# Two transformer layers with causal and differential attention and expert feed-forward parts

A Trainium2 kernel in raw Bass, and a series of changes to it. Each change is traced through the code, then its result is given.

The kernel takes 2048 tokens in four chunks of 512 and runs them through two layers; every engine walks the same `PROGRAM` list and executes its own branch of each step. The tensor engine puts most results into two PSUM pairs of two banks each, which the steps in `RING` take in turn by `RANK[step] % 2`, and the rest into single banks. `ring_free` makes the tensor engine wait until the earlier holder of a pair has been read. `keys0` fills `inner(c)` with the `la` product and the gate logits, which the vector engine reads, while `inner0` fills its own pair with the products that the scalar engine copies to `yk_of` and `vw_of`. Semaphores order all of this, with counts per chunk taken from `PER` through `at`, and the sync engine's queue moves the inputs, scratch tensors and outputs.

## The inputs

The reference program's inputs, by name, type and shape:

~~~text
L0_attn_in_features: float32 [8, 256, 128]
L0_attn_w_q: float32 [1024, 128]
L0_attn_w_k: float32 [1024, 128]
L0_attn_w_v: float32 [1024, 128]
L0_attn_w_o: float32 [128, 1024]
L0_ffn_wi: float32 [512, 128]
L0_ffn_bi: float32 [512]
L0_ffn_wo: float32 [128, 512]
L0_ffn_bo: float32 [128]
L0_ffn_lora_A: float32 [8, 16, 128]
L0_ffn_lora_B: float32 [8, 512, 16]
L0_ffn_gate_w: float32 [8, 128]
L0_ffn_gate_b: float32 [8]
L1_attn_Wq: float32 [256, 128]
L1_attn_Wk: float32 [256, 128]
L1_attn_Wv: float32 [256, 128]
L1_attn_Wo: float32 [128, 256]
L1_attn_lq1: float32 [16, 8]
L1_attn_lk1: float32 [16, 8]
L1_attn_lq2: float32 [16, 8]
L1_attn_lk2: float32 [16, 8]
L1_attn_rms_scale: float32 [16]
L1_ffn_Wr: float32 [128, 32]
L1_ffn_br: float32 [32]
L1_ffn_Wg_s: float32 [128, 64]
L1_ffn_bg_s: float32 [64]
L1_ffn_Wu_s: float32 [128, 64]
L1_ffn_bu_s: float32 [64]
L1_ffn_Wd_s: float32 [64, 128]
L1_ffn_bd_s: float32 [128]
L1_ffn_Wg: float32 [32, 128, 64]
L1_ffn_bg: float32 [32, 64]
L1_ffn_Wu: float32 [32, 128, 64]
L1_ffn_bu: float32 [32, 64]
L1_ffn_Wd: float32 [32, 64, 128]
L1_ffn_bd: float32 [32, 128]
~~~

## The kernel

This version passes the check below. Parts that the changes do not touch are left out, as marked.

~~~python
from contextlib import ExitStack
import numpy as np
import concourse.bass as bass
from concourse import mybir
ALU = mybir.AluOpType
ACT = mybir.ActivationFunctionType
F32 = mybir.dt.float32
BF16 = mybir.dt.bfloat16
U32 = mybir.dt.uint32
AX = mybir.AxisListType.X
P = 128
D = 128
BATCHES, SEQ = 8, 256
CHUNK = 512
CB = CHUNK // SEQ
TILES = CHUNK // P
CHUNKS = BATCHES * SEQ // CHUNK
EPS = 1e-5
MASKED = -1e30
TWO_ONES = float(np.array([0x3F803F80], np.uint32).view(np.float32)[0])
OT = 1024 // P
E0, R0 = 8, 16
FB = 512 // P
SCALE0 = 1.0 / 32.0
HEADS, DH = 16, 8
HC = 2 * HEADS
DV = 2 * DH
HR = 3
VW1 = 32
SCALE1 = 1.0 / float(np.sqrt(DH))
TERM_PAIRS = 6
TERMS = TERM_PAIRS * DH
TERMS_OF = ((slice(2, 5), slice(0, 6, 5), slice(1, 2)), (slice(0, 3), slice(3, 6, 2), slice(4, 5)))
MROWS = TERMS + 2
KROWS = MROWS + 3
HALF = 64
LAM0 = 0.8
GROUPS = 4
GH = HEADS // GROUPS
GHC = 2 * GH
E1, INNER = 32, 64
PAIRS = E1 // 2
TOPK = 8
QUAD = 32
BLOCKS = SEQ // QUAD
UNITS = 3 * GROUPS
STEPS = PAIRS + 1
FRONT = ("load", "norm0", "scale0", "turn0", "keys0", "router0", "inner0", "scores0", "picks0", "probs0", "hidden0",
         "hidden1", "out0", "back0", "norm1", "scale1", "turn1", "router1", "choose1", "queries1", "keys1", "store", "values1",
         "weights1")
RING = ("turn0", "keys0", "inner0", "scores0", "picks0", "probs0", "hidden0", "hidden1", "out0", "turn1", "router1",
        "queries1", "keys1", "values1", "max", "score", "fin")
BANK4 = ("minus", "values", "weights1", "out1")
def order(text):
    return [tuple(int(x) if x.isdigit() else x for x in token.split("/")) for token in text.split()]
PROGRAM = order("""
# ... lines 57 to 114 left out
TAKERS = [step for step in PROGRAM if step[0] in RING]
USERS4 = [step for step in PROGRAM if step[0] in BANK4]
RANK = {step: n for n, step in enumerate(TAKERS)}
RANK4 = {step: n for n, step in enumerate(USERS4)}
N_WEIGHTS = 11 + 4 + 1 + 4 + P // DV
N_CONSTS = 4
N_MASKS = 10
ROOM_ROWS_IN = 16 * 4
QK_IN = 16 * 2 * 2
MROWS_IN = 16 * 2
N_SETUP_VEC = 6
def build(nc, t):
    with ExitStack() as ctx:
        def sb(name, shape, dt=F32):
            return ctx.enter_context(nc.sbuf_tensor(name, shape, dt))
        def sem(name):
            return ctx.enter_context(nc.semaphore(name))
        pairs = [ctx.enter_context(nc.psum_tensor(f"scores{n}", [P, 2, 512], F32)) for n in range(2)]
        single = [ctx.enter_context(nc.psum_tensor(f"bank{n}", [P, 512], F32)) for n in range(4, 8)]
# ... lines 134 to 137 left out
        identb, mask_q = ident_h[:, 1, :], mask_h[:, 1, :]
        minus_half = sb("minus_half", [P, HC])
        late_key = sb("late_key", [2, SEQ], BF16)
        early_query = sb("early_query", [2, SEQ], BF16)
        iota8 = sb("iota8", [P, E0])
        mt = sb("mt", [P, P])
        vo = sb("vo", [P, P])
        wi_t = sb("wi_t", [P, 512])
        bi = sb("bi", [P, FB])
        wo_t = sb("wo_t", [P, FB, P])
        bo = sb("bo", [P, 1])
        bo2 = sb("bo2", [P, 1])
        lag = sb("lag", [P, E0 * R0 + E0])
        la, gate_w = lag[:, 0:E0 * R0], lag[:, E0 * R0:]
        lb = sb("lb", [P, 512])
        gate_b = sb("gate_b", [P, E0])
        wq1 = sb("wq1", [P, 2 * P])
        wk1 = sb("wk1", [P, 2 * P])
        wv1 = sb("wv1", [P, 2 * P])
        wo1 = sb("wo1", [P, 2, P])
        wo1s = sb("wo1s", [P, 2, P])
        rms_col = sb("rms_col", [P, 1])
# ... lines 160 to 241 left out
        def tiles(name):
            return [r[name].rearrange("p (c d) -> p c d", c=TILES) for r in room_of]
        def halves(name):
            return [r[name].rearrange("p (j t) -> p j t", j=2) for r in room_of]
# ... lines 246 to 279 left out
        s_power = sem("power")
        s_xn0 = sem("xn0")
        s_xnt_ps = sem("xnt_ps")
        s_xnt_sb = sem("xnt_sb")
        s_yk_ps = sem("yk_ps")
        s_yk_sb = sem("yk_sb")
        s_vw_ps = sem("vw_ps")
        s_vw_sb = sem("vw_sb")
        s_s0_ps = sem("s0_ps")
        s_nb0 = sem("nb0")
        s_p0_done = sem("p0_done")
        s_pt_ps = sem("pt_ps")
        s_pt_sb = sem("pt_sb")
        s_att_ps = sem("att_ps")
        s_logits_ps = sem("logits_ps")
        s_lsub = sem("lsub")
        s_lexp_done = sem("lexp_done")
        s_um_done = sem("um_done")
        s_umt_ps = sem("umt_ps")
        s_umt_sb = sem("umt_sb")
        s_inter_ps = [sem("inter_ps_even"), sem("inter_ps_odd")]
        s_inter2_ps = [sem("inter2_ps_even"), sem("inter2_ps_odd")]
# ... lines 302 to 363 left out
        s_out_stored = sem("out_stored")
        s_dve_link = sem("dve_link")
        s_qk_in = [[s_qk_in00, s_qk_in01], [s_qk_in10, s_qk_in11]]
        s_parts_stored = [s_parts_stored0, s_parts_stored1]
        s_wb_in = [s_wb_in0, s_wb_in1]
        s_x_in = [s_x_in0, s_x_in1]
        PER = dict(x_in=16, var0=1, rstd0=1, xn0=TILES, xnt_ps=1, xnt_sb=1, yk_ps=1, yk_sb=1, vw_ps=1, vw_sb=1,
                   s0_ps=CB, nb0=1, p0_done=TILES, pt_ps=CB, pt_sb=CB, att_ps=1, logits_ps=1, lsub=1,
                   lexp_done=1, um_done=2, umt_ps=2, umt_sb=2, inter_ps=FB, inter2_ps=FB, ha_done=FB, hb_done=FB,
                   hsum_done=FB, zt_ps=1, zt_sb=1, z_ps=1, z_read=1, th0_done=TILES, var1=1, rstd1=1, xn1_done=TILES, xnt1_ps=1,
                   xnt1_sb=1, router_ps=1, rl_done=1, rexp_done=1, w_done=1, wt_ps=1, wt_sb=1, wt_stored=16,
                   qk_ps=4, qk_rest=4, part1=4, part2=4, part3=4, parts_stored=16 * 6, v_ps=2, v_sb=2,
                   max_ps=CB * UNITS, nmax_done=CB * UNITS, mp_done=CB, mrow_ps=CB, mrow_sb=CB, mrow_in=CB * MROWS_IN,
                   sc_ps=CB * UNITS, pk_done=CB * UNITS, pk_masked=CB * UNITS, pv_ps=CB * GROUPS,
                   oc_done=CB * GROUPS, osq=CB, ms_done=CB, orms_done=CB,
                   oct_sb=CB, s1_ps=1, s1_read=1, fth_done=1, fg_done=1, fin_ps=1, out_done=1, out_stored=16)
        def at(i, name, k):
            return i * PER[name] + k
        def gates(n):
            return n // STEPS * PAIRS + min(n % STEPS, PAIRS)
        def side(c):
            return int(c == 1)
        def pair_of(step):
            if step[0] == "back0":
                return RANK["out0", step[1]] % 2
            return RANK[step] % 2
        def inner(c):
            return pairs[pair_of(("keys0", c))][:, :, :].rearrange("p n (k s) -> p (n k) s", s=2 * P)
        def group(c, b, g):
            return (c * CB + b) * GROUPS + g
        def unit(c, b, g, u):
            return 3 * group(c, b, g) + u
        def ring_free(pe, step):
            if RANK[step] < 2:
# ... lines 398 to 400 left out
                pe.wait_ge(s_nmax_done, unit(c, *rest) + 1)
            elif kind == "score":
                pe.wait_ge(s_pk_done, unit(c, *rest) + 1)
            elif kind == "turn0":
                pe.wait_ge(s_xnt_sb, at(c, "xnt_sb", 1))
            elif kind == "keys0":
                pe.wait_ge(s_um_done, at(c, "um_done", 2))
            elif kind == "inner0":
                pe.wait_ge(s_yk_sb, at(c, "yk_sb", 1))
                pe.wait_ge(s_vw_sb, at(c, "vw_sb", 1))
            elif kind == "scores0":
                pe.wait_ge(s_p0_done, at(c, "p0_done", TILES))
            elif kind == "picks0":
                pe.wait_ge(s_umt_sb, at(c, "umt_sb", 2))
            elif kind == "probs0":
                pe.wait_ge(s_pt_sb, at(c, "pt_sb", CB))
            elif kind == "hidden0":
                pe.wait_ge(s_hb_done[c % 2], at(c // 2, "hb_done", 2))
# ... lines 419 to 434 left out
        def bank4_free(pe, step):
            if RANK4[step] < 1:
                return
            kind, c, *rest = USERS4[RANK4[step] - 1]
            if kind == "minus":
                pe.wait_ge(s_mrow_sb, at(c, "mrow_sb", rest[0] + 1))
            elif kind == "values":
                pe.wait_ge(s_oc_done, group(c, *rest) + 1)
            elif kind == "weights1":
                pe.wait_ge(s_wt_sb, at(c, "wt_sb", 1))
            elif kind == "out1":
                pe.wait_ge(s_s1_read, at(c, "s1_read", 1))
# ... lines 447 to 449 left out
        def _(sp):
            def steps(program):
                for step in program:
                    kind, c, *rest = step
                    if kind == "load":
                        if c >= 2:
                            sp.wait_ge(s_var1, at(2 * (c - 2), "var1", 1))
                        sp.dma_start(x_of[side(c)], t["x"][c]).then_inc(s_x_in[c % 2], 16)
                    elif kind == "store":
                        for n in range(2):
                            for a in range(3):
                                done, name = ((s_part1, "part1"), (s_part2, "part2"), (s_part3, "part3"))[a]
                                terms = TERMS_OF[n][a]
                                for f in range(2):
                                    sp.wait_ge(done, at(c, name, 2 * n + f + 1))
                                    dst = t["parts_dram"][c, n, f * 2 * GH:(f + 1) * 2 * GH].rearrange("h m d w t -> (h m d) w t")
                                    src = parts[:, a, 2 * n + f, :].unsqueeze(1)
                                    sp.dma_start(dst[:, terms, :], src.to_broadcast([P, len(range(TERM_PAIRS)[terms]), CHUNK])).then_inc(
                                        s_parts_stored[f], 16)
                    elif kind == "fetch":
                        b = rest[0]
                        for f in range(2):
                            heads = slice(f * 2 * GH, (f + 1) * 2 * GH)
                            sp.wait_ge(s_parts_stored[f], at(c, "parts_stored", 16 * 6))
                            if c:
                                sp.wait_ge(s_sc_ps, unit(c - 1, b, 2 * f + 1, 2) + 1)
                            else:
                                sp.wait_ge(s_rooms, 3)
                            for n, dst in enumerate((qa, ka)):
                                for m in range(2):
                                    src = t["parts_dram"][c, n, heads, m].rearrange("h d w t -> (d w) h t")
                                    sp.dma_start(dst[m * HALF:m * HALF + TERMS, b, heads, :],
                                                 src[:, :, b * SEQ:(b + 1) * SEQ]).then_inc(s_qk_in[b][f], 16)
                    elif kind == "minus":
                        b = rest[0]
                        sp.wait_ge(s_mrow_sb, at(c, "mrow_sb", b + 1))
                        for m in range(2):
                            row = m * HALF + MROWS
                            sp.dma_start(qa[row:row + 3, b, :, :],
                                         mrows[m * 3 * HEADS:(m + 1) * 3 * HEADS, b * SEQ:(b + 1) * SEQ]).then_inc(s_mrow_in, 16)
                    elif kind == "weights1":
                        sp.wait_ge(s_wt_sb, at(c, "wt_sb", 1))
                        sp.dma_start(t["wt_dram"][c], hs[INNER:INNER + E1, c % 2, :]).then_inc(s_wt_stored, 16)
                    elif kind == "wb":
                        k, slot = c % (PAIRS // 2), c % 2
                        sp.wait_ge(s_wt_stored, at(c // (PAIRS // 2), "wt_stored", 16))
                        if c >= 2:
                            sp.wait_ge(s_ga_done, 2 * (c - 1))
                        src = t["wt_dram"][c // (PAIRS // 2)].rearrange("(j e) t -> e j t", e=2)
                        for e in range(2):
                            sp.dma_start(wb[e * INNER:(e + 1) * INNER, slot, :, :],
                                         src[e, 2 * k:2 * k + 2, :].partition_broadcast(INNER)).then_inc(s_wb_in[slot], 16)
                    elif kind == "fin":
                        sp.wait_ge(s_out_done, at(c, "out_done", 1))
                        sp.dma_start(t["out"][c], out[:, :, :]).then_inc(s_out_stored, 16)
            def load(dst, src):
                sp.dma_start(dst, src).then_inc(s_weights_in, 16)
                n_weights[0] += 1
            steps(PROGRAM[:1])
            sp.dma_start(kq_room, t["wkq"]).then_inc(s_kq_in, 16)
            sp.dma_start(gate_w[:, :], t["gate_w"]).then_inc(s_early_in, 16)
            sp.dma_start(gate_b[:, :], t["gate_b"].partition_broadcast(P)).then_inc(s_early_in, 16)
            sp.dma_start(la[:, :], t["la"]).then_inc(s_early_in, 16)
            sp.dma_start(vo_room, t["wvo"]).then_inc(s_vo_in, 16)
            steps(PROGRAM[1:2])
            for dst, name in ((wi_t, "wi_t"), (bi, "bi"), (lb, "lb"), (bo, "bo"), (wo_t, "wo_t")):
                sp.dma_start(dst[tuple(slice(None) for _ in dst.shape)], t[name]).then_inc(s_ffn_in, 16)
            for dst, name in ((wr, "wr"), (wq1, "wq1"), (wk1, "wk1"), (wv1, "wv1"),
                              (wo1, "wo1"), (wg, "wg"), (wu, "wu"), (wd, "wd"),
# ... lines 519 to 529 left out
            assert n_weights[0] == N_WEIGHTS
            sp.wait_ge(s_masks_ready, N_MASKS)
            sp.wait_ge(s_rooms, 3)
            for dst, rows in ((qa, early_query), (ka, late_key)):
                for m in range(2):
                    row = m * HALF + TERMS
                    sp.dma_start(dst[row:row + 2, :, :, :].rearrange("r b h q -> r (b h) q"),
                                 rows[:, :].unsqueeze(1).to_broadcast([2, CB * HEADS, SEQ])).then_inc(s_room_rows, 16)
            steps(PROGRAM[2:])
            sp.wait_ge(s_out_stored, at(CHUNKS - 1, "out_stored", 16))
        wall = 16 * N_WEIGHTS
        @block.tensor
        def _(pe):
            mm = nc.tensor.matmul
            def fold(b, room, done):
                for o in range(OT):
                    last = mm(bank[b][:, 0:P], room[:, 0, o * P:(o + 1) * P], room[:, 1, o * P:(o + 1) * P],
                              start=(o == 0), stop=(o == OT - 1))
                last.then_inc(done, 1)
            pe.wait_ge(s_consts_ready, N_CONSTS)
            def front(name, c, pair):
                one, two = pairs[pair][:, 0, :], pairs[pair][:, 1, :]
                if name == "turn0":
                    pe.wait_ge(s_xn0, at(c, "xn0", TILES))
                    for k in range(TILES):
                        last = nc.tensor.transpose(one[:, k * P:(k + 1) * P], xn_of[side(c)][:, k, :], ident[:, :])
                    last.then_inc(s_xnt_ps, 1)
                elif name == "keys0":
                    if c == 0:
                        pe.wait_ge(s_early_in, 16 * 3)
                    pe.wait_ge(s_xnt_sb, at(c, "xnt_sb", 1))
                    for k in range(TILES):
                        last = mm(inner(c)[:, k, 0:E0 * R0 + E0], xnt_of[side(c)][:, k * P:(k + 1) * P], lag[:, :],
                                  start=(k % 2 == 0), stop=True, skip_group_check=True)
                    last.then_inc(s_logits_ps, 1)
                elif name == "inner0":
                    if c == 0:
                        pe.wait_ge(s_kq_in, 16)
                        fold(4, kq_room, s_mt_done)
                        pe.wait_ge(s_vo_in, 16)
                        fold(5, vo_room, s_vo_done)
                        pe.wait_ge(s_mt_copied, 1)
                    mm(one, mt[:, :], xnt_of[side(c)][:, :], start=True, stop=True).then_inc(s_yk_ps, 1)
                    if c == 0:
                        pe.wait_ge(s_vo_copied, 1)
                    for k in range(TILES):
                        last = mm(two[:, k * P:(k + 1) * P], xnt_of[side(c)][:, k * P:(k + 1) * P], vo[:, :], start=(k == 0), stop=True, skip_group_check=True)
                    last.then_inc(s_vw_ps, 1)
                elif name == "scores0":
                    if c == 0:
                        pe.wait_ge(s_masks_ready, N_MASKS)
                    pe.wait_ge(s_yk_sb, at(c, "yk_sb", 1))
                    for b in range(CB):
                        s = pairs[pair][:, b, :]
# ... lines 584 to 587 left out
                        mm(s[:, P:3 * P], xnt_of[side(c)][:, base + P:base + SEQ], yk_of[side(c)][:, base:base + SEQ], start=False, stop=True,
                           skip_group_check=True).then_inc(s_s0_ps, 1)
                elif name == "picks0":
                    for j in range(2):
                        pe.wait_ge(s_um_done, at(c, "um_done", j + 1))
                        for k in range(TILES):
                            last = nc.tensor.transpose(pairs[pair][:, j, k * P:(k + 1) * P], um_of[side(c)][:, j, k, :], ident[:, :])
                        last.then_inc(s_umt_ps, 1)
                elif name == "probs0":
                    for b in range(CB):
                        pe.wait_ge(s_p0_done, at(c, "p0_done", 2 * b + 2))
                        s = pairs[pair][:, b, :]
                        nc.tensor.transpose(s[:, 0:P], p0_of[c][:, 2 * b, 0:P], ident[:, :])
                        nc.tensor.transpose(s[:, P:2 * P], p0_of[c][:, 2 * b + 1, 0:P], ident[:, :])
                        nc.tensor.transpose(s[:, 2 * P:3 * P], p0_of[c][:, 2 * b + 1, P:SEQ], ident[:, :]).then_inc(s_pt_ps, 1)
                elif name.startswith("hidden"):
                    blocks = [2 * int(name[6:]) + n for n in range(2)]
                    if c == 0 and blocks[0] == 0:
                        pe.wait_ge(s_ffn_in, 16 * 5)
                    for n, f in enumerate(blocks):
# ... lines 608 to 610 left out
                        mm(pairs[pair][:, n, :], lb[:, f * P:(f + 1) * P], umt_of[side(c)][:, 0, :], start=False, stop=True,
                           skip_group_check=True).then_inc(s_inter_ps[c % 2], 1)
                    for n, f in enumerate(blocks):
                        if f == 0:
                            pe.wait_ge(s_umt_sb, at(c, "umt_sb", 2))
                        pe.wait_ge(s_ha_done[c % 2], at(c // 2, "ha_done", f + 1))
                        mm(pairs[pair][:, n, :], lb[:, f * P:(f + 1) * P], umt_of[side(c)][:, 1, :], start=False, stop=True,
                           skip_group_check=True).then_inc(s_inter2_ps[c % 2], 1)
                elif name == "out0":
                    pe.wait_ge(s_vw_sb, at(c, "vw_sb", 1))
                    for b in range(CB):
                        pe.wait_ge(s_pt_sb, at(c, "pt_sb", b + 1))
                        k = 2 * b
                        mm(one[:, k * P:(k + 1) * P], pt0_of[side(c)][:, b, 0:P], vw_of[side(c)][:, k, :], start=(b == 0), stop=True, skip_group_check=True)
# ... lines 625 to 678 left out
            def up(n):
                c, j = divmod(n, STEPS)
                if j == PAIRS:
                    return
                if n:
                    pe.wait_ge(s_h_done, n)
                mm(bank[6], wu[:, j * P:(j + 1) * P], xnt1[:, c % 2, :], start=True, stop=True).then_inc(s_up_ps, 1)
            def down(n):
                c, j = divmod(n, STEPS)
                pe.wait_ge(s_h_done, n + 1)
                if j == 0:
                    if c:
                        pe.wait_ge(s_fg_done, at(c - 1, "fg_done", 1))
                if j == PAIRS:
                    pe.wait_ge(s_wt_sb, at(c, "wt_sb", 1))
                    m = mm(bank[7], wds[:, :], hs[:, c % 2, :], start=False, stop=True)
                else:
                    m = mm(bank[7], wd[:, j, :], h1[:, n % HR, :], start=(j == 0), stop=False)
                m.then_inc(s_acc_ps, 1)
# ... lines 698 to 714 left out
            for step in PROGRAM:
# ... lines 716 to 773 left out
                elif kind == "out1":
                    pe.wait_ge(s_oct_sb, at(c, "oct_sb", CB))
                    for f in range(2):
                        last = mm(bank[4], wo1s[:, f, :], oct_[:, f, :], start=(f == 0), stop=(f == 1))
# ... lines 778 to 784 left out
        def _(act):
            A = nc.scalar.activation
            def front(name, c, pair):
                if name == "scale0":
                    act.wait_ge(s_rstd0, at(c, "rstd0", 1))
                    for k in range(TILES):
                        A(xn_of[side(c)][:, k, :], x_of[side(c)][:, k, :], ACT.Identity, bias=shift_of[side(c)][:, k:k + 1],
# ... lines 792 to 796 left out
                    for k in range(TILES):
                        A(xn1[:, k, :], x1[:, c % 2, k, :], ACT.Identity, bias=shift_of[side(c)][:, k:k + 1],
                          scale=rstd_of[side(c)][:, k:k + 1]).then_inc(s_xn1_done, 1)
                elif name == "turn0":
                    act.wait_ge(s_xnt_ps, at(c, "xnt_ps", 1))
                    A(xnt_of[side(c)][:, :], pairs[pair][:, 0, :], ACT.Copy).then_inc(s_xnt_sb, 1)
                elif name == "router0":
                    act.wait_ge(s_lsub, at(c, "lsub", 1))
                    A(lexp_of[side(c)][:, :, :], lexp_of[side(c)][:, :, :], ACT.Exp).then_inc(s_lexp_done, 1)
                elif name == "inner0":
                    if c == 0:
                        act.wait_ge(s_mt_done, 1)
                        A(mt[:, :], bank[4][:, 0:P], ACT.Copy).then_inc(s_mt_copied, 1)
                    act.wait_ge(s_yk_ps, at(c, "yk_ps", 1))
                    A(yk_of[side(c)][:, :], pairs[pair][:, 0, :], ACT.Copy).then_inc(s_yk_sb, 1)
                    if c == 0:
                        act.wait_ge(s_vo_done, 1)
                        A(vo[:, :], bank[5][:, 0:P], ACT.Copy).then_inc(s_vo_copied, 1)
                    act.wait_ge(s_vw_ps, at(c, "vw_ps", 1))
                    A(vw_of[side(c)][:, :, :], pairs[pair][:, 1, :].rearrange("p (c d) -> p c d", d=D), ACT.Copy).then_inc(s_vw_sb, 1)
                elif name == "scores0":
                    act.wait_ge(s_nb0, at(c, "nb0", 1))
                    for k in range(TILES):
                        w = P if k % 2 == 0 else SEQ
                        o = 0 if k % 2 == 0 else P
                        A(p0_of[c][:, k, 0:w], pairs[pair][:, k // 2, o:o + w], ACT.Exp, bias=nbias0_of[side(c)][:, k:k + 1], scale=SCALE0,
                          accum_out=l0_of[side(c)][:, k:k + 1]).then_inc(s_p0_done, 1)
                elif name == "picks0":
                    for j in range(2):
                        act.wait_ge(s_umt_ps, at(c, "umt_ps", j + 1))
                        A(umt_of[side(c)][:, j, :], pairs[pair][:, j, :], ACT.Copy).then_inc(s_umt_sb, 1)
                elif name == "probs0":
                    for b in range(CB):
                        act.wait_ge(s_pt_ps, at(c, "pt_ps", b + 1))
                        A(pt0_of[side(c)][:, b, :], pairs[pair][:, b, 0:3 * P], ACT.Copy).then_inc(s_pt_sb, 1)
                elif name.startswith("hidden"):
                    if c == 0 and name == "hidden0":
# ... lines 834 to 853 left out
                elif name == "turn1":
                    act.wait_ge(s_xnt1_ps, at(c, "xnt1_ps", 1))
                    if c >= 2:
# ... lines 857 to 859 left out
                        act.wait_ge(s_v_ps, at(c - 2, "v_ps", 2))
                    A(xnt1[:, c % 2, :], pairs[pair][:, 0, :], ACT.Copy).then_inc(s_xnt1_sb, 1)
                elif name == "router1":
                    act.wait_ge(s_rl_done, at(c, "rl_done", 1))
                    A(rexp[:, :, :], rlog[:, :, :], ACT.Exp, scale=-1.0).then_inc(s_rexp_done, 1)
                elif name in ("queries1", "keys1"):
                    if c and name == "queries1":
                        for f in range(2):
                            act.wait_ge(s_parts_stored[f], at(c - 1, "parts_stored", 16 * 6))
                    first = 0 if name == "queries1" else 2
                    for f in range(2):
# ... lines 871 to 934 left out
            def const(ins):
                ins.then_inc(s_consts_ready, 1)
            def mask(ins):
                ins.then_inc(s_masks_ready, 1)
# ... lines 939 to 1014 left out
        def _(dve):
            V = nc.vector
            count = [0]
            def link(ins):
                count[0] += 1
                ins.then_inc(s_dve_link, 1)
                dve.wait_ge(s_dve_link, count[0])
            def setup(ins):
                ins.then_inc(s_setup_vec, 1)
            dve.wait_ge(s_consts_ready, N_CONSTS)
            def setup_late():
# ... lines 1026 to 1034 left out
                link(V.reduce_sum(lam_e[:, 0, :], lam_in[:, 0, :].rearrange("p (h d) -> p h d", d=DH), AX))
                V.reduce_sum(lam_e[:, 1, :], lam_in[:, 2, :].rearrange("p (h d) -> p h d", d=DH), AX).then_inc(s_lam_exp, 1)
                dve.wait_ge(s_setup_act, 1)
                link(V.scalar_tensor_tensor(out=lam[:, :], in0=lam_e[:, 0, :], scalar=LAM0, in1=lam_e[:, 1, :],
# ... lines 1039 to 1042 left out
                link(ins)
            def statistics(c, src, var_ready):
                for k in range(TILES):
                    ins = V.bn_stats(stats_of[side(c)][:, k, :], src[:, k, :])
                link(ins)
                for k in range(TILES):
                    ins = V.bn_aggr(mv_of[side(c)][:, k, :], stats_of[side(c)][:, k, :])
                link(ins)
                V.tensor_scalar(less_of[side(c)][:, :], mv_of[side(c)][:, :, 0], -1.0, None, ALU.mult)
                V.tensor_scalar(vare_of[side(c)][:, :], mv_of[side(c)][:, :, 1], EPS, None, ALU.add).then_inc(var_ready, 1)
            def wide(ap, n):
                return ap.unsqueeze(2).to_broadcast([P, ap.shape[1], n])
            def front(name, c, pair):
                one, two = pairs[pair][:, 0, :], pairs[pair][:, 1, :]
                if name == "norm0":
                    dve.wait_ge(s_x_in[c % 2], at(c // 2, "x_in", 16))
                    if c >= 2:
                        dve.wait_ge(s_xn1_done, at(2 * (c - 2), "xn1_done", TILES))
                    statistics(c, x_of[side(c)], s_var0)
                elif name == "keys0":
                    if c == 0:
                        dve.wait_ge(s_early_in, 16 * 3)
                    dve.wait_ge(s_logits_ps, at(c, "logits_ps", 1))
                    link(V.tensor_tensor(logit_of[side(c)][:, :, :], inner(c)[:, :, E0 * R0:E0 * R0 + E0],
                                         gate_b[:, :].unsqueeze(1).to_broadcast([P, TILES, E0]), ALU.add))
                    for k in range(TILES):
                        ins = V.max(top_of[side(c)][:, k, :], logit_of[side(c)][:, k, :])
                    link(ins)
                    V.tensor_tensor(lexp_of[side(c)][:, :, E0:], top_of[side(c)][:, :, 0:2],
                                    top_of[side(c)][:, :, 0:1].to_broadcast([P, TILES, 2]), ALU.subtract)
                    V.tensor_tensor(lexp_of[side(c)][:, :, 0:E0], logit_of[side(c)][:, :, :],
                                    top_of[side(c)][:, :, 0:1].to_broadcast([P, TILES, E0]), ALU.subtract).then_inc(s_lsub, 1)
                elif name == "router0":
                    for k in range(TILES):
# ... lines 1077 to 1079 left out
                    for j in range(2):
                        ins = V.tensor_tensor(pick_of[side(c)][:, j, :, :], iota8[:, :].unsqueeze(1).to_broadcast([P, TILES, E0]),
                                              topf_of[side(c)][:, :, j:j + 1].to_broadcast([P, TILES, E0]), ALU.is_equal)
                    link(ins)
                    link(V.tensor_tensor(pick_of[side(c)][:, 1, :, :], pick_of[side(c)][:, 1, :, :], pick_of[side(c)][:, 0, :, :], ALU.subtract))
                elif name == "inner0":
                    for j in range(2):
                        V.tensor_tensor(um_of[side(c)][:, j, :, :].rearrange("p c (e r) -> p c e r", r=R0),
                                        inner(c)[:, :, 0:E0 * R0].rearrange("p c (e r) -> p c e r", r=R0),
                                        pick_of[side(c)][:, j, :, :].unsqueeze(3).to_broadcast([P, TILES, E0, R0]), ALU.mult).then_inc(s_um_done, 1)
                    dve.wait_ge(s_lexp_done, at(c, "lexp_done", 1))
                    V.reduce_sum(lsum_of[side(c)][:, :], lexp_of[side(c)][:, :, 0:E0], AX)
                    link(V.tensor_tensor(hvs_of[side(c)][:, :], lexp_of[side(c)][:, :, E0], lexp_of[side(c)][:, :, E0 + 1], ALU.add))
                    link(V.reciprocal(lsum_of[side(c)][:, :], lsum_of[side(c)][:, :]))
                    link(V.scalar_tensor_tensor(out=hvs_of[side(c)][:, :], in0=hvs_of[side(c)][:, :], scalar=0.5, in1=lsum_of[side(c)][:, :],
                                                op0=ALU.mult, op1=ALU.mult))
                elif name == "scores0":
                    for b in range(CB):
                        dve.wait_ge(s_s0_ps, at(c, "s0_ps", b + 1))
                        V.tensor_reduce(nmax0_of[side(c)][:, 2 * b:2 * b + 1], pairs[pair][:, b, 0:P], AX, ALU.max, negate=True)
                        ins = V.tensor_reduce(nmax0_of[side(c)][:, 2 * b + 1:2 * b + 2], pairs[pair][:, b, P:3 * P], AX, ALU.max, negate=True)
# ... lines 1101 to 1105 left out
                elif name == "out0":
                    dve.wait_ge(s_p0_done, at(c, "p0_done", TILES))
                    link(V.reciprocal(rl0_of[side(c)][:, :], l0_of[side(c)][:, :]))
                    link(V.tensor_tensor(rl0_of[side(c)][:, :], rl0_of[side(c)][:, :], hvs_of[side(c)][:, :], ALU.mult))
                    dve.wait_ge(s_att_ps, at(c, "att_ps", 1))
                    link(V.tensor_tensor(tmp0_of[side(c)][:, :, :], one.rearrange("p (c d) -> p c d", d=D), wide(rl0_of[side(c)][:, :], D), ALU.mult))
                elif name == "back0":
                    dve.wait_ge(s_th0_done, at(c, "th0_done", TILES))
                    V.tensor_tensor(gate0_of[side(c)][:, :, :], two.rearrange("p (c d) -> p c d", d=D), tmp0_of[side(c)][:, :, :], ALU.mult).then_inc(s_z_read, 1)
                    dve.wait_ge(s_z_read, at(c, "z_read", 1))
                    link(V.scalar_tensor_tensor(out=gate0_of[side(c)][:, :, :], in0=xn_of[side(c)][:, :, :], scalar=1.0, in1=gate0_of[side(c)][:, :, :],
# ... lines 1117 to 1120 left out
                elif name == "router1":
# ... lines 1122 to 1124 left out
                    V.tensor_tensor(rlog[:, :, :], one[:, 0:TILES * E1].rearrange("p (c e) -> p c e", e=E1),
                                    br[:, :].unsqueeze(1).to_broadcast([P, TILES, E1]), ALU.add).then_inc(s_rl_done, 1)
                elif name == "choose1":
                    dve.wait_ge(s_rexp_done, at(c, "rexp_done", 1))
# ... lines 1129 to 1167 left out
            for step in PROGRAM:
# ... lines 1169 to 1211 left out
                elif kind == "turn":
# ... lines 1213 to 1219 left out
                    link(V.tensor_tensor(on[:, :, :].rearrange("p q (h d) -> p (q h) d", d=DV),
                                         oc[:, k, :].rearrange("p q (h d) -> p (q h) d", d=DV),
                                         wide(orms[:, b, :, :].rearrange("p q h -> p (q h)"), DV), ALU.mult))
                    V.transpose(oct_[:, :, b * SEQ:(b + 1) * SEQ], on[:, :, :]).then_inc(s_oct_sb, 1)
                elif kind == "end":
                    dve.wait_ge(s_s1_ps, at(c, "s1_ps", 1))
                    dve.wait_ge(s_fth_done, at(c, "fth_done", 1))
                    if c:
                        dve.wait_ge(s_fin_ps, c)
                    V.scalar_tensor_tensor(out=fg[:, :], in0=fth[:, :], scalar=1.0, in1=bank[4], op0=ALU.add, op1=ALU.mult).then_inc(s_s1_read, 1)
                    dve.wait_ge(s_s1_read, at(c, "s1_read", 1))
                    V.scalar_tensor_tensor(out=fg[:, :], in0=bank[7], scalar=bds[:, 0:1], in1=fg[:, :], op0=ALU.add, op1=ALU.mult).then_inc(s_fg_done, 1)
                elif kind == "fin":
                    dve.wait_ge(s_fin_ps, at(c, "fin_ps", 1))
                    if c:
                        dve.wait_ge(s_out_stored, at(c - 1, "out_stored", 16))
                    V.tensor_tensor(out[:, :, :], x1[:, c % 2, :, :],
                                    pairs[pair_of(step)][:, 0, :].rearrange("p (c d) -> p c d", d=D), ALU.add).then_inc(s_out_done, 1)
def l0_and_l1_kernel(nc, a, out):
    t = dict(a)
    t["out"] = out
    t["parts_dram"] = nc.dram_tensor("parts_scratch", (CHUNKS, 2, HEADS, 2, DH, TERM_PAIRS, CHUNK), BF16, kind="Internal").ap()
    t["wt_dram"] = nc.dram_tensor("wt_scratch", (CHUNKS, E1, CHUNK), F32, kind="Internal").ap()
    build(nc, t)
def kernel(**inputs):
    import numpy as _np
    import concourse.bacc as _bacc
    from concourse import mybir as _mybir
    from concourse.bass_utils import run_bass_kernel_spmd as _run
    v = {k: _np.asarray(x) for k, x in inputs.items()}
    def rows(w, n):
        return w.reshape(n, -1, w.shape[1]).transpose(1, 0, 2)
    a = {
        "x": v["L0_attn_in_features"].reshape(CHUNKS, TILES, P, D).transpose(0, 2, 1, 3),
        "wkq": _np.stack([rows(v["L0_attn_w_k"], OT).reshape(P, -1), rows(v["L0_attn_w_q"], OT).reshape(P, -1)], 1),
        "wvo": _np.stack([rows(v["L0_attn_w_v"], OT).reshape(P, -1), rows(v["L0_attn_w_o"].T, OT).reshape(P, -1)], 1),
        "wi_t": v["L0_ffn_wi"].T,
        "bi": v["L0_ffn_bi"].reshape(FB, P).T,
        "wo_t": rows(v["L0_ffn_wo"].T, FB),
        "bo": v["L0_ffn_bo"].reshape(P, 1),
        "la": v["L0_ffn_lora_A"].reshape(E0 * R0, D).T,
        "lb": v["L0_ffn_lora_B"].transpose(0, 2, 1).reshape(E0 * R0, 512),
        "gate_w": v["L0_ffn_gate_w"].T,
        "gate_b": v["L0_ffn_gate_b"],
        "wq1": v["L1_attn_Wq"].T, "wk1": v["L1_attn_Wk"].T, "wv1": v["L1_attn_Wv"].T,
        "wo1": v["L1_attn_Wo"].T.reshape(2, 2, GH, DV, D).transpose(2, 1, 3, 0, 4).reshape(P, 2, D),
        "lq1": v["L1_attn_lq1"].reshape(-1), "lk1": v["L1_attn_lk1"].reshape(-1),
        "lq2": v["L1_attn_lq2"].reshape(-1), "lk2": v["L1_attn_lk2"].reshape(-1),
        "rms": v["L1_attn_rms_scale"].reshape(DV, 1),
        "wr": v["L1_ffn_Wr"], "br": v["L1_ffn_br"],
        "wg": v["L1_ffn_Wg"].transpose(1, 0, 2).reshape(D, -1), "wu": v["L1_ffn_Wu"].transpose(1, 0, 2).reshape(D, -1),
        "wd": v["L1_ffn_Wd"].reshape(PAIRS, P, D).transpose(1, 0, 2),
        "bg": v["L1_ffn_bg"].reshape(PAIRS, P).T, "bu": v["L1_ffn_bu"].reshape(PAIRS, P).T,
        "wgus": _np.concatenate([v["L1_ffn_Wg_s"], v["L1_ffn_Wu_s"]], 1),
        "wds": _np.concatenate([v["L1_ffn_Wd_s"], v["L1_ffn_bd"]], 0),
        "bgs": v["L1_ffn_bg_s"].reshape(INNER, 1), "bus": v["L1_ffn_bu_s"].reshape(INNER, 1),
        "bds": v["L1_ffn_bd_s"].reshape(D, 1),
    }
    nc = _bacc.Bacc("TRN2", target_bir_lowering=False, num_devices=1, dynamic_dma_scratch_size=1024)
    arrays, aps = {}, {}
    for name, x in a.items():
        x = _np.ascontiguousarray(x)
        arrays[f"in_{name}"] = x
        aps[name] = nc.dram_tensor(f"in_{name}", x.shape, _mybir.dt.from_np(x.dtype), kind="ExternalInput").ap()
    out = nc.dram_tensor("out", (CHUNKS, P, TILES, D), _mybir.dt.float32, kind="ExternalOutput").ap()
    l0_and_l1_kernel(nc, aps, out)
    r = _run(nc, [arrays], core_ids=[0])
    got = r.results[0]["out"]
    return got.transpose(0, 2, 1, 3).reshape(BATCHES, SEQ, D)
~~~

## The check

Each version is built for the chip and then run in the instruction-level simulator with its race detector on. The run must end, and the outputs must be finite and agree with the reference within bounds. A version can fail by a data race (a PSUM bank conflict among them), a semaphore race, a deadlock, NaN or inf, wrong values, a read of memory that it has not written, or a refusal by the build. The simulator fills memory that was never written with NaN and refuses most reads of bytes that still belong to an earlier tile.

## Change 1, to the kernel above

This one passes the check and is taken as given; a later change starts from it.

~~~diff
--- before.py
+++ after.py
@@ -292,6 +292,7 @@
         s_pt_sb = sem("pt_sb")
         s_att_ps = sem("att_ps")
         s_logits_ps = sem("logits_ps")
+        s_u_ps = sem("u_ps")
         s_lsub = sem("lsub")
         s_lexp_done = sem("lexp_done")
         s_um_done = sem("um_done")
~~~

## Change 2, on top of change 1

~~~diff
--- before.py
+++ after.py
@@ -369,7 +369,7 @@
         s_wb_in = [s_wb_in0, s_wb_in1]
         s_x_in = [s_x_in0, s_x_in1]
         PER = dict(x_in=16, var0=1, rstd0=1, xn0=TILES, xnt_ps=1, xnt_sb=1, yk_ps=1, yk_sb=1, vw_ps=1, vw_sb=1,
-                   s0_ps=CB, nb0=1, p0_done=TILES, pt_ps=CB, pt_sb=CB, att_ps=1, logits_ps=1, lsub=1,
+                   s0_ps=CB, nb0=1, p0_done=TILES, pt_ps=CB, pt_sb=CB, att_ps=1, logits_ps=1, u_ps=1, lsub=1,
                    lexp_done=1, um_done=2, umt_ps=2, umt_sb=2, inter_ps=FB, inter2_ps=FB, ha_done=FB, hb_done=FB,
                    hsum_done=FB, zt_ps=1, zt_sb=1, z_ps=1, z_read=1, th0_done=TILES, var1=1, rstd1=1, xn1_done=TILES, xnt1_ps=1,
                    xnt1_sb=1, router_ps=1, rl_done=1, rexp_done=1, w_done=1, wt_ps=1, wt_sb=1, wt_stored=16,
@@ -388,8 +388,6 @@
             if step[0] == "back0":
                 return RANK["out0", step[1]] % 2
             return RANK[step] % 2
-        def inner(c):
-            return pairs[pair_of(("keys0", c))][:, :, :].rearrange("p n (k s) -> p (n k) s", s=2 * P)
         def group(c, b, g):
             return (c * CB + b) * GROUPS + g
         def unit(c, b, g, u):
@@ -405,10 +403,11 @@
             elif kind == "turn0":
                 pe.wait_ge(s_xnt_sb, at(c, "xnt_sb", 1))
             elif kind == "keys0":
+                pe.wait_ge(s_yk_sb, at(c, "yk_sb", 1))
+                pe.wait_ge(s_lsub, at(c, "lsub", 1))
+            elif kind == "inner0":
+                pe.wait_ge(s_vw_sb, at(c, "vw_sb", 1))
                 pe.wait_ge(s_um_done, at(c, "um_done", 2))
-            elif kind == "inner0":
-                pe.wait_ge(s_yk_sb, at(c, "yk_sb", 1))
-                pe.wait_ge(s_vw_sb, at(c, "vw_sb", 1))
             elif kind == "scores0":
                 pe.wait_ge(s_p0_done, at(c, "p0_done", TILES))
             elif kind == "picks0":
@@ -560,18 +559,20 @@
                         pe.wait_ge(s_early_in, 16 * 3)
                     pe.wait_ge(s_xnt_sb, at(c, "xnt_sb", 1))
                     for k in range(TILES):
-                        last = mm(inner(c)[:, k, 0:E0 * R0 + E0], xnt_of[side(c)][:, k * P:(k + 1) * P], lag[:, :],
-                                  start=(k % 2 == 0), stop=True, skip_group_check=True)
+                        last = mm(two[:, k * E0:(k + 1) * E0], xnt_of[side(c)][:, k * P:(k + 1) * P], gate_w[:, :], start=(k == 0), stop=True, skip_group_check=True)
                     last.then_inc(s_logits_ps, 1)
-                elif name == "inner0":
                     if c == 0:
                         pe.wait_ge(s_kq_in, 16)
                         fold(4, kq_room, s_mt_done)
+                        pe.wait_ge(s_mt_copied, 1)
+                    mm(one, mt[:, :], xnt_of[side(c)][:, :], start=True, stop=True).then_inc(s_yk_ps, 1)
+                elif name == "inner0":
+                    for k in range(TILES):
+                        last = mm(one[:, k * P:(k + 1) * P], xnt_of[side(c)][:, k * P:(k + 1) * P], la[:, :], start=(k == 0), stop=True, skip_group_check=True)
+                    last.then_inc(s_u_ps, 1)
+                    if c == 0:
                         pe.wait_ge(s_vo_in, 16)
                         fold(5, vo_room, s_vo_done)
-                        pe.wait_ge(s_mt_copied, 1)
-                    mm(one, mt[:, :], xnt_of[side(c)][:, :], start=True, stop=True).then_inc(s_yk_ps, 1)
-                    if c == 0:
                         pe.wait_ge(s_vo_copied, 1)
                     for k in range(TILES):
                         last = mm(two[:, k * P:(k + 1) * P], xnt_of[side(c)][:, k * P:(k + 1) * P], vo[:, :], start=(k == 0), stop=True, skip_group_check=True)
@@ -801,15 +802,16 @@
                 elif name == "turn0":
                     act.wait_ge(s_xnt_ps, at(c, "xnt_ps", 1))
                     A(xnt_of[side(c)][:, :], pairs[pair][:, 0, :], ACT.Copy).then_inc(s_xnt_sb, 1)
-                elif name == "router0":
-                    act.wait_ge(s_lsub, at(c, "lsub", 1))
-                    A(lexp_of[side(c)][:, :, :], lexp_of[side(c)][:, :, :], ACT.Exp).then_inc(s_lexp_done, 1)
-                elif name == "inner0":
+                elif name == "keys0":
                     if c == 0:
                         act.wait_ge(s_mt_done, 1)
                         A(mt[:, :], bank[4][:, 0:P], ACT.Copy).then_inc(s_mt_copied, 1)
                     act.wait_ge(s_yk_ps, at(c, "yk_ps", 1))
                     A(yk_of[side(c)][:, :], pairs[pair][:, 0, :], ACT.Copy).then_inc(s_yk_sb, 1)
+                elif name == "router0":
+                    act.wait_ge(s_lsub, at(c, "lsub", 1))
+                    A(lexp_of[side(c)][:, :, :], lexp_of[side(c)][:, :, :], ACT.Exp).then_inc(s_lexp_done, 1)
+                elif name == "inner0":
                     if c == 0:
                         act.wait_ge(s_vo_done, 1)
                         A(vo[:, :], bank[5][:, 0:P], ACT.Copy).then_inc(s_vo_copied, 1)
@@ -1064,7 +1066,7 @@
                     if c == 0:
                         dve.wait_ge(s_early_in, 16 * 3)
                     dve.wait_ge(s_logits_ps, at(c, "logits_ps", 1))
-                    link(V.tensor_tensor(logit_of[side(c)][:, :, :], inner(c)[:, :, E0 * R0:E0 * R0 + E0],
+                    link(V.tensor_tensor(logit_of[side(c)][:, :, :], two[:, 0:TILES * E0].rearrange("p (c e) -> p c e", e=E0),
                                          gate_b[:, :].unsqueeze(1).to_broadcast([P, TILES, E0]), ALU.add))
                     for k in range(TILES):
                         ins = V.max(top_of[side(c)][:, k, :], logit_of[side(c)][:, k, :])
@@ -1084,10 +1086,11 @@
                     link(ins)
                     link(V.tensor_tensor(pick_of[side(c)][:, 1, :, :], pick_of[side(c)][:, 1, :, :], pick_of[side(c)][:, 0, :, :], ALU.subtract))
                 elif name == "inner0":
+                    dve.wait_ge(s_u_ps, at(c, "u_ps", 1))
                     for j in range(2):
-                        V.tensor_tensor(um_of[side(c)][:, j, :, :].rearrange("p c (e r) -> p c e r", r=R0),
-                                        inner(c)[:, :, 0:E0 * R0].rearrange("p c (e r) -> p c e r", r=R0),
-                                        pick_of[side(c)][:, j, :, :].unsqueeze(3).to_broadcast([P, TILES, E0, R0]), ALU.mult).then_inc(s_um_done, 1)
+                        V.tensor_tensor(um_of[side(c)][:, j, :, :].rearrange("p c (e r) -> p (c e) r", r=R0),
+                                        one.rearrange("p (g r) -> p g r", r=R0),
+                                        wide(pick_of[side(c)][:, j, :, :].rearrange("p c e -> p (c e)"), R0), ALU.mult).then_inc(s_um_done, 1)
                     dve.wait_ge(s_lexp_done, at(c, "lexp_done", 1))
                     V.reduce_sum(lsum_of[side(c)][:, :], lexp_of[side(c)][:, :, 0:E0], AX)
                     link(V.tensor_tensor(hvs_of[side(c)][:, :], lexp_of[side(c)][:, :, E0], lexp_of[side(c)][:, :, E0 + 1], ALU.add))
~~~

The change moves the `mt` product into `keys0` beside the gate logits, moves the `la` product into `inner0` beside the `vo` product, and adapts the waits. Two things are to be checked: whether the new `ring_free` waits cover every read of the `keys0` and `inner0` pairs, and whether the first chunk's waits on `s_mt_done`, `s_mt_copied` and `s_yk_ps` can all be met in each engine's program order.

In `keys0` the logits go to `two` and the `mt` product to `one`. The vector engine reads `two` once, inside `link`, which waits for that read, and increments `s_lsub` afterwards; the scalar engine reads `one` once, and that copy increments `s_yk_sb`. In `inner0` the `la` product goes to `one`, whose two `um_of` reads make up the 2 of `s_um_done`, and the `vo` product to `two`, whose one copy increments `s_vw_sb`. Each pair's two waits therefore count every read of it, and each bank has a single reading engine.

In chunk 0 the tensor engine first increments `s_logits_ps`, then `fold(4, kq_room, s_mt_done)` gives `s_mt_done` its 1. The scalar engine's `keys0` branch waits for that, copies `bank[4]` and gives `s_mt_copied` 1. The tensor engine then issues the `mt` product and gives `s_yk_ps` 1, the scalar engine's next wait. The scalar `router0` branch needs `s_lsub`, which the vector engine's `keys0` branch reaches from `s_logits_ps` and the loads counted by `s_early_in`, so no wait points at later work.

Verdict: it passes the check.

Result: the version passed the check.

## Change 3, on top of change 2

~~~diff
--- before.py
+++ after.py
@@ -141,15 +141,15 @@
         early_query = sb("early_query", [2, SEQ], BF16)
         iota8 = sb("iota8", [P, E0])
         mt = sb("mt", [P, P])
-        vo = sb("vo", [P, P])
+        lavo = sb("lavo", [P, 2 * P])
+        la, vo = lavo[:, 0:P], lavo[:, P:2 * P]
         wi_t = sb("wi_t", [P, 512])
         bi = sb("bi", [P, FB])
         wo_t = sb("wo_t", [P, FB, P])
         bo = sb("bo", [P, 1])
         bo2 = sb("bo2", [P, 1])
-        lag = sb("lag", [P, E0 * R0 + E0])
-        la, gate_w = lag[:, 0:E0 * R0], lag[:, E0 * R0:]
         lb = sb("lb", [P, 512])
+        gate_w = sb("gate_w", [P, E0])
         gate_b = sb("gate_b", [P, E0])
         wq1 = sb("wq1", [P, 2 * P])
         wk1 = sb("wk1", [P, 2 * P])
@@ -283,7 +283,6 @@
         s_xnt_sb = sem("xnt_sb")
         s_yk_ps = sem("yk_ps")
         s_yk_sb = sem("yk_sb")
-        s_vw_ps = sem("vw_ps")
         s_vw_sb = sem("vw_sb")
         s_s0_ps = sem("s0_ps")
         s_nb0 = sem("nb0")
@@ -368,7 +367,7 @@
         s_parts_stored = [s_parts_stored0, s_parts_stored1]
         s_wb_in = [s_wb_in0, s_wb_in1]
         s_x_in = [s_x_in0, s_x_in1]
-        PER = dict(x_in=16, var0=1, rstd0=1, xn0=TILES, xnt_ps=1, xnt_sb=1, yk_ps=1, yk_sb=1, vw_ps=1, vw_sb=1,
+        PER = dict(x_in=16, var0=1, rstd0=1, xn0=TILES, xnt_ps=1, xnt_sb=1, yk_ps=1, yk_sb=1, vw_sb=1,
                    s0_ps=CB, nb0=1, p0_done=TILES, pt_ps=CB, pt_sb=CB, att_ps=1, logits_ps=1, u_ps=1, lsub=1,
                    lexp_done=1, um_done=2, umt_ps=2, umt_sb=2, inter_ps=FB, inter2_ps=FB, ha_done=FB, hb_done=FB,
                    hsum_done=FB, zt_ps=1, zt_sb=1, z_ps=1, z_read=1, th0_done=TILES, var1=1, rstd1=1, xn1_done=TILES, xnt1_ps=1,
@@ -388,6 +387,8 @@
             if step[0] == "back0":
                 return RANK["out0", step[1]] % 2
             return RANK[step] % 2
+        def inner(pair):
+            return pairs[pair][:, :, :].rearrange("p n (k s) -> p (n k) s", s=2 * P)
         def group(c, b, g):
             return (c * CB + b) * GROUPS + g
         def unit(c, b, g, u):
@@ -567,16 +568,15 @@
                         pe.wait_ge(s_mt_copied, 1)
                     mm(one, mt[:, :], xnt_of[side(c)][:, :], start=True, stop=True).then_inc(s_yk_ps, 1)
                 elif name == "inner0":
-                    for k in range(TILES):
-                        last = mm(one[:, k * P:(k + 1) * P], xnt_of[side(c)][:, k * P:(k + 1) * P], la[:, :], start=(k == 0), stop=True, skip_group_check=True)
-                    last.then_inc(s_u_ps, 1)
                     if c == 0:
                         pe.wait_ge(s_vo_in, 16)
                         fold(5, vo_room, s_vo_done)
+                    if c == 0:
                         pe.wait_ge(s_vo_copied, 1)
                     for k in range(TILES):
-                        last = mm(two[:, k * P:(k + 1) * P], xnt_of[side(c)][:, k * P:(k + 1) * P], vo[:, :], start=(k == 0), stop=True, skip_group_check=True)
-                    last.then_inc(s_vw_ps, 1)
+                        last = mm(inner(pair)[:, k, :], xnt_of[side(c)][:, k * P:(k + 1) * P], lavo[:, :],
+                                  start=(k % 2 == 0), stop=True, skip_group_check=True)
+                    last.then_inc(s_u_ps, 1)
                 elif name == "scores0":
                     if c == 0:
                         pe.wait_ge(s_masks_ready, N_MASKS)
@@ -815,8 +815,8 @@
                     if c == 0:
                         act.wait_ge(s_vo_done, 1)
                         A(vo[:, :], bank[5][:, 0:P], ACT.Copy).then_inc(s_vo_copied, 1)
-                    act.wait_ge(s_vw_ps, at(c, "vw_ps", 1))
-                    A(vw_of[side(c)][:, :, :], pairs[pair][:, 1, :].rearrange("p (c d) -> p c d", d=D), ACT.Copy).then_inc(s_vw_sb, 1)
+                    act.wait_ge(s_u_ps, at(c, "u_ps", 1))
+                    A(vw_of[side(c)][:, :, :], inner(pair)[:, :, P:2 * P], ACT.Copy).then_inc(s_vw_sb, 1)
                 elif name == "scores0":
                     act.wait_ge(s_nb0, at(c, "nb0", 1))
                     for k in range(TILES):
@@ -1088,9 +1088,9 @@
                 elif name == "inner0":
                     dve.wait_ge(s_u_ps, at(c, "u_ps", 1))
                     for j in range(2):
-                        V.tensor_tensor(um_of[side(c)][:, j, :, :].rearrange("p c (e r) -> p (c e) r", r=R0),
-                                        one.rearrange("p (g r) -> p g r", r=R0),
-                                        wide(pick_of[side(c)][:, j, :, :].rearrange("p c e -> p (c e)"), R0), ALU.mult).then_inc(s_um_done, 1)
+                        V.tensor_tensor(um_of[side(c)][:, j, :, :].rearrange("p c (e r) -> p c e r", r=R0),
+                                        inner(pair)[:, :, 0:P].rearrange("p c (e r) -> p c e r", r=R0),
+                                        pick_of[side(c)][:, j, :, :].unsqueeze(3).to_broadcast([P, TILES, E0, R0]), ALU.mult).then_inc(s_um_done, 1)
                     dve.wait_ge(s_lexp_done, at(c, "lexp_done", 1))
                     V.reduce_sum(lsum_of[side(c)][:, :], lexp_of[side(c)][:, :, 0:E0], AX)
                     link(V.tensor_tensor(hvs_of[side(c)][:, :], lexp_of[side(c)][:, :, E0], lexp_of[side(c)][:, :, E0 + 1], ALU.add))
~~~

The change puts `la` and `vo` side by side in `lavo`, computes both products with one matmul per tile, and signals both readers through `s_u_ps`. Two things are to be checked: whether `start=(k % 2 == 0)` keeps both tiles' results in each bank, and whether the reads of `inner(pair)` into `vw_of` and `um_of` never have two engines in one PSUM bank at once.

`inner(pair)` views a pair as four tiles of 256 columns, two in each 512-column bank. Tiles 0 and 2 come first in their banks and have `start` set; tiles 1 and 3 write the other 256 columns without it. A starting matmul clears the written-bits of its whole bank but no data, so the second tile overwrites its own clear columns and the first tile's result stays. All four results are kept.

In every tile `la` fills columns `0:P` and `vo` fills `P:2 * P`, so each bank holds data for two readers. The one increment of `s_u_ps` releases both: the scalar engine copies `inner(pair)[:, :, P:2 * P]`, and the vector engine reads `inner(pair)[:, :, 0:P]` twice. The scalar engine's earlier wait on `s_lsub` lies before those vector reads, and the vector engine's wait on `s_lexp_done` lies after them. Nothing orders the two engines on the same bank. The Trainium skill's page "PSUM — Partial Sum Buffer" counts read against read, even at disjoint columns, as a collision that returns wrong data.

Verdict: it fails with a data race.

Result: the version failed with a data race.

~~~text
PsumBankConflict: PSUM bank conflict (core 0): Activation READ(scores0) and the earlier DVE READ(scores0) both use PSUM bank 0, partitions 0-31, and nothing orders them: the earlier instruction is DVE instruction #37 and engine Activation is only synchronized with DVE instructions through #27. Two engines may not access one 2048-byte PSUM bank within the same 32-partition quadrant at the same time, reads included and whether or not their bytes overlap (here partitions 0-127 on DVE and 0-127 on Activation): the bank is one single-ported RAM per partition and the hardware does not arbitrate. On trn2 the NEFF runs to completion and NRT reports TRAINIUM_NC_ERROR_TYPE_PSUM_COLLISION (NRT_EXEC_COMPLETED_WITH_ERR, code 1004), a colliding read can return corrupted data and a colliding Activation or DVE write is mostly dropped; measured for every pairing of a PE write, an Activation read or write and a DVE read or write in one block, clean across quadrants and across banks. Order the two with a semaphore wait, or put them on different banks. (neuron-cc's scheduler fences such pairs, in a pass concourse does not run; Tile serializes the accesses to each PSUM bank.)
[cut]
~~~

## Change 4, on top of change 2

~~~diff
--- before.py
+++ after.py
@@ -141,15 +141,15 @@
         early_query = sb("early_query", [2, SEQ], BF16)
         iota8 = sb("iota8", [P, E0])
         mt = sb("mt", [P, P])
-        vo = sb("vo", [P, P])
+        lavo = sb("lavo", [P, 2 * P])
+        la, vo = lavo[:, 0:P], lavo[:, P:2 * P]
         wi_t = sb("wi_t", [P, 512])
         bi = sb("bi", [P, FB])
         wo_t = sb("wo_t", [P, FB, P])
         bo = sb("bo", [P, 1])
         bo2 = sb("bo2", [P, 1])
-        lag = sb("lag", [P, E0 * R0 + E0])
-        la, gate_w = lag[:, 0:E0 * R0], lag[:, E0 * R0:]
         lb = sb("lb", [P, 512])
+        gate_w = sb("gate_w", [P, E0])
         gate_b = sb("gate_b", [P, E0])
         wq1 = sb("wq1", [P, 2 * P])
         wk1 = sb("wk1", [P, 2 * P])
@@ -283,7 +283,6 @@
         s_xnt_sb = sem("xnt_sb")
         s_yk_ps = sem("yk_ps")
         s_yk_sb = sem("yk_sb")
-        s_vw_ps = sem("vw_ps")
         s_vw_sb = sem("vw_sb")
         s_s0_ps = sem("s0_ps")
         s_nb0 = sem("nb0")
@@ -368,7 +367,7 @@
         s_parts_stored = [s_parts_stored0, s_parts_stored1]
         s_wb_in = [s_wb_in0, s_wb_in1]
         s_x_in = [s_x_in0, s_x_in1]
-        PER = dict(x_in=16, var0=1, rstd0=1, xn0=TILES, xnt_ps=1, xnt_sb=1, yk_ps=1, yk_sb=1, vw_ps=1, vw_sb=1,
+        PER = dict(x_in=16, var0=1, rstd0=1, xn0=TILES, xnt_ps=1, xnt_sb=1, yk_ps=1, yk_sb=1, vw_sb=1,
                    s0_ps=CB, nb0=1, p0_done=TILES, pt_ps=CB, pt_sb=CB, att_ps=1, logits_ps=1, u_ps=1, lsub=1,
                    lexp_done=1, um_done=2, umt_ps=2, umt_sb=2, inter_ps=FB, inter2_ps=FB, ha_done=FB, hb_done=FB,
                    hsum_done=FB, zt_ps=1, zt_sb=1, z_ps=1, z_read=1, th0_done=TILES, var1=1, rstd1=1, xn1_done=TILES, xnt1_ps=1,
@@ -388,6 +387,8 @@
             if step[0] == "back0":
                 return RANK["out0", step[1]] % 2
             return RANK[step] % 2
+        def inner(pair):
+            return pairs[pair][:, :, :].rearrange("p n (k s) -> p (n k) s", s=2 * P)
         def group(c, b, g):
             return (c * CB + b) * GROUPS + g
         def unit(c, b, g, u):
@@ -567,16 +568,15 @@
                         pe.wait_ge(s_mt_copied, 1)
                     mm(one, mt[:, :], xnt_of[side(c)][:, :], start=True, stop=True).then_inc(s_yk_ps, 1)
                 elif name == "inner0":
-                    for k in range(TILES):
-                        last = mm(one[:, k * P:(k + 1) * P], xnt_of[side(c)][:, k * P:(k + 1) * P], la[:, :], start=(k == 0), stop=True, skip_group_check=True)
-                    last.then_inc(s_u_ps, 1)
                     if c == 0:
                         pe.wait_ge(s_vo_in, 16)
                         fold(5, vo_room, s_vo_done)
+                    if c == 0:
                         pe.wait_ge(s_vo_copied, 1)
                     for k in range(TILES):
-                        last = mm(two[:, k * P:(k + 1) * P], xnt_of[side(c)][:, k * P:(k + 1) * P], vo[:, :], start=(k == 0), stop=True, skip_group_check=True)
-                    last.then_inc(s_vw_ps, 1)
+                        last = mm(inner(pair)[:, k, :], xnt_of[side(c)][:, k * P:(k + 1) * P], lavo[:, :],
+                                  start=(k % 2 == 0), stop=True, skip_group_check=True)
+                    last.then_inc(s_u_ps, 1)
                 elif name == "scores0":
                     if c == 0:
                         pe.wait_ge(s_masks_ready, N_MASKS)
@@ -815,8 +815,8 @@
                     if c == 0:
                         act.wait_ge(s_vo_done, 1)
                         A(vo[:, :], bank[5][:, 0:P], ACT.Copy).then_inc(s_vo_copied, 1)
-                    act.wait_ge(s_vw_ps, at(c, "vw_ps", 1))
-                    A(vw_of[side(c)][:, :, :], pairs[pair][:, 1, :].rearrange("p (c d) -> p c d", d=D), ACT.Copy).then_inc(s_vw_sb, 1)
+                    act.wait_ge(s_u_ps, at(c, "u_ps", 1))
+                    A(vw_of[side(c)][:, :, :], inner(pair)[:, :, P:2 * P], ACT.Copy).then_inc(s_vw_sb, 1)
                 elif name == "scores0":
                     act.wait_ge(s_nb0, at(c, "nb0", 1))
                     for k in range(TILES):
@@ -1086,11 +1086,11 @@
                     link(ins)
                     link(V.tensor_tensor(pick_of[side(c)][:, 1, :, :], pick_of[side(c)][:, 1, :, :], pick_of[side(c)][:, 0, :, :], ALU.subtract))
                 elif name == "inner0":
-                    dve.wait_ge(s_u_ps, at(c, "u_ps", 1))
+                    dve.wait_ge(s_vw_sb, at(c, "vw_sb", 1))
                     for j in range(2):
-                        V.tensor_tensor(um_of[side(c)][:, j, :, :].rearrange("p c (e r) -> p (c e) r", r=R0),
-                                        one.rearrange("p (g r) -> p g r", r=R0),
-                                        wide(pick_of[side(c)][:, j, :, :].rearrange("p c e -> p (c e)"), R0), ALU.mult).then_inc(s_um_done, 1)
+                        V.tensor_tensor(um_of[side(c)][:, j, :, :].rearrange("p c (e r) -> p c e r", r=R0),
+                                        inner(pair)[:, :, 0:P].rearrange("p c (e r) -> p c e r", r=R0),
+                                        pick_of[side(c)][:, j, :, :].unsqueeze(3).to_broadcast([P, TILES, E0, R0]), ALU.mult).then_inc(s_um_done, 1)
                     dve.wait_ge(s_lexp_done, at(c, "lexp_done", 1))
                     V.reduce_sum(lsum_of[side(c)][:, :], lexp_of[side(c)][:, :, 0:E0], AX)
                     link(V.tensor_tensor(hvs_of[side(c)][:, :], lexp_of[side(c)][:, :, E0], lexp_of[side(c)][:, :, E0 + 1], ALU.add))
~~~

The change joins `la` and `vo` in `lavo`, computes both products with one matmul per tile, and has the vector engine wait on `s_vw_sb` before forming `um_of`. Two things are to be checked: whether `s_vw_sb` orders the `um_of` reads after both the matmuls and the scalar engine's read of the same banks, and whether `start=(k % 2 == 0)` preserves both tiles' results in each bank.

The last of the four matmuls increments `s_u_ps`, and matmuls complete in program order, so that count covers all four. The scalar engine waits for it, copies `inner(pair)[:, :, P:2 * P]`, and the completed copy increments `s_vw_sb`. Only then does the vector engine pass `dve.wait_ge(s_vw_sb, at(c, "vw_sb", 1))` and read `inner(pair)[:, :, 0:P]`. The three engines use the banks one after another. The copy needs nothing from the vector engine's `inner0` branch: the scalar `router0` before it needs `s_lsub` from the vector engine's `keys0`, and chunk 0 adds `s_vo_done` from the tensor engine. The pair's next taker waits for `s_vw_sb` and both counts of `s_um_done`.

Tiles 0 and 1 share the first bank at columns 0-255 and 256-511, and tiles 2 and 3 the second. The Trainium skill's page "PSUM — Partial Sum Buffer" has a starting matmul clear its whole bank's written-bits but not the data. Tiles 1 and 3 therefore overwrite clear columns, and tiles 0 and 2 keep their results.

Verdict: it passes the check.

Result: the version passed the check.
